# A change to a kernel

A Trainium2 kernel in raw Bass. Each change is traced through the code before it is run; then its result is given, and at the end why.

## The inputs

From the reference program:

~~~python
kernel_name = 'mk_seq_postln_d1_jaxref_r4_dfec09'
_drawn_inputs = setup_inputs
def setup_inputs(seed: int=0):
    np.random.seed(seed)
    _w = jnp.asarray
    def _L0_attn_setup():
        import jax, jax.numpy as jnp
        import numpy as np
        B, T, C = (4, 512, 256)
        NUM_HEADS = 16
        OUT_DIM = 256
        HEAD_DIM = OUT_DIM // NUM_HEADS
        key = jax.random.key(seed)
        kx, kk, kq, kv, kp = jax.random.split(key, 5)
        return {'x': jax.random.normal(kx, (B, T, C), dtype=jnp.float32), 'W_key': jax.random.normal(kk, (OUT_DIM, C), dtype=jnp.float32), 'W_query': jax.random.normal(kq, (OUT_DIM, C), dtype=jnp.float32), 'W_value': jax.random.normal(kv, (OUT_DIM, C), dtype=jnp.float32), 'W_proj': jax.random.normal(kp, (OUT_DIM, OUT_DIM), dtype=jnp.float32)}
    _L0_attn_in = _L0_attn_setup()
    def _L0_ffn_setup():
        import jax, jax.numpy as jnp
        import numpy as np
        DIM = 256
        NUM_EXPERTS = 8
        HIDDEN = 1024
        CAP_FACTOR = 2.0
        B, S = (4, 512)
        key = jax.random.key(seed)
        ks = jax.random.split(key, 6)
        scale_r = 1.0 / np.sqrt(DIM)
        scale_1 = 1.0 / np.sqrt(DIM)
        scale_2 = 1.0 / np.sqrt(HIDDEN)
        return {'x': jax.random.normal(ks[0], (B, S, DIM), dtype=jnp.float32), 'router_w': jax.random.uniform(ks[1], (NUM_EXPERTS, DIM), jnp.float32, -scale_r, scale_r), 'w1': jax.random.uniform(ks[2], (NUM_EXPERTS, DIM, HIDDEN), jnp.float32, -scale_1, scale_1), 'b1': jax.random.uniform(ks[3], (NUM_EXPERTS, HIDDEN), jnp.float32, -scale_1, scale_1), 'w2': jax.random.uniform(ks[4], (NUM_EXPERTS, HIDDEN, DIM), jnp.float32, -scale_2, scale_2), 'b2': jax.random.uniform(ks[5], (NUM_EXPERTS, DIM), jnp.float32, -scale_2, scale_2)}
    _L0_ffn_in = _L0_ffn_setup()
    _d = {'L0_attn_x': _L0_attn_in['x'], 'L0_attn_W_key': _L0_attn_in['W_key'], 'L0_attn_W_query': _L0_attn_in['W_query'], 'L0_attn_W_value': _L0_attn_in['W_value'], 'L0_attn_W_proj': _L0_attn_in['W_proj'], 'L0_ffn_router_w': _L0_ffn_in['router_w'], 'L0_ffn_w1': _L0_ffn_in['w1'], 'L0_ffn_b1': _L0_ffn_in['b1'], 'L0_ffn_w2': _L0_ffn_in['w2'], 'L0_ffn_b2': _L0_ffn_in['b2']}
    _x0 = _d['L0_attn_x']
    _d['L0_attn_x'] = jax.random.normal(jax.random.fold_in(jax.random.key(seed), 1), (8, 512, 256), dtype=_x0.dtype)
    del _x0
    return _d
def setup_inputs(seed=0):
    import zlib
    import numpy as np
    out = dict(_drawn_inputs(seed))
    spreads = {}
    factors = {'L0_ffn_b1': 8.0, 'L0_ffn_b2': 8.0}
    for name, (base, spread) in spreads.items():
        noise = np.random.default_rng([zlib.crc32(name.encode()), seed]).standard_normal(out[name].shape)
        drawn = base * np.exp(spread * noise) if base else spread * noise
        out[name] = jnp.asarray(drawn.astype(out[name].dtype))
    for name, factor in factors.items():
        out[name] = (out[name] * factor).astype(out[name].dtype)
    return out
~~~

## The kernel

This version passes the check below. Parts that the changes do not touch are left out, as marked.

~~~python
import numpy as np
import concourse.bass as bass
from concourse import mybir
from contextlib import ExitStack
F32 = mybir.dt.float32
F32R = mybir.dt.float32r
BF16 = mybir.dt.bfloat16
I32 = mybir.dt.int32
U32 = mybir.dt.uint32
ALU = mybir.AluOpType
ACT = mybir.ActivationFunctionType
AX = mybir.AxisListType
P = 128
B, T, C = 8, 512, 256
H, D = 16, 16
E, HID = 8, 1024
CAP = int(T * 2.0 / E) + 1
KC = C // P
TT = T // P
KH = HID // P
PAIRS = H // 2
GROUPS = H // 4
VW = 32
BIG_NEG = -1.0e30
EPS = 1e-5
S_SCALE = float(C) ** -1 * float(D) ** -0.5
O_SCALE = float(C) ** -0.5 * float(C) ** -0.5
K_PARTS = (0, 0, 1, 1, 0, 2)
Q_PARTS = (0, 1, 0, 1, 2, 0)
BLOCKS = len(K_PARTS) + len(Q_PARTS)
KQ = len(K_PARTS) * D
KM = KQ + 3
ST_UNITS = (((0, 0, 0),), ((0, 1, 0), (0, 3, 384)), ((0, 2, 0), (1, 2, 256)), ((1, 0, 0),), ((1, 1, 0), (1, 3, 384)))
UP = len(ST_UNITS)
ST_AT = {(h, kb): (u, c) for u, unit in enumerate(ST_UNITS) for h, kb, c in unit}
N_UNITS = [(qb, h - heads + 1, heads) for h in range(H) for qb, heads in ((3, 1), (2, 1), (1, 2), (0, 4)) if (h + 1) % heads == 0]
NU = len(N_UNITS)
N_QUARTER = NU // 4
ST_RING, N_RING, PT_RING = 2, 3, 4
STAGES = (
# ... lines 41 to 75 left out
SECOND_AT = (
# ... lines 77 to 83 left out
NAT_LEAD = 3
HH = H // 2
HALF = T // 2
B_AT = 64
EARLY = 6
ROUNDS = -(-CAP // 8)
PIECES = 4
CUT_AT = [(B - 1, 12 + 3 * piece) for piece in range(2 * PIECES)]
NEXT_CUT_AT, NEXT_LOW_AT = ((B, 1), (B, 12)), (B, 11)
PICK_AT = ((B - 2, 33), (B - 2, 35), (B, 3))
ROUND_AT = [(B - 1, place) for place in (11, 12, 14, 15, 17, 18, 20, 21, 23, 24, 26, 27, 29, 31, 33, 35, 37)]
STARTED = [(-2, stage, n) for stage in ("qk", "v", "stack") for n in range(4)]
STARTED += [(-1, stage, n) for stage in ("qk", "v") for n in range(4)]
STARTED += [(-1, "stack", 0), (-1, "nmcut", 0), (-1, "nm", 0)]
AV_PLACES = (4, 5, 6, 7)
BY_ACT = ("qk", "v", "nm", "ot")
BY_DVE = ("onorm", "proj", "pick", "picked")
def steps():
    for i in range(-3, B + 1):
        for g in range(4):
            nat_b, nat_0 = (4 * i + g + NAT_LEAD) // 4, (4 * i + g + NAT_LEAD) % 4 * N_QUARTER
            for k in range(10):
# ... lines 106 to 123 left out
                for gg, kk, stage, ahead, n in STAGES:
                    if (gg, kk) == (g, k) and 0 <= i + ahead < B and (i, stage, n) not in STARTED:
                        yield stage, i + ahead, n
                for gg, kk, stage, n in SECOND_AT:
# ... lines 128 to 146 left out
                if (i, place) == PICK_AT[2]:
                    yield "picked", 0, 0
                    yield "joined", 0, 0
                    yield "fetch", 0, 0
def numbers(stages):
    return {x: n for n, x in enumerate(x for x in steps() if x[0] in stages)}
def pick_round(nc, link, pool, best, at, r):
    src, eight = pool[r % 2], slice(8 * r, 8 * r + 8)
    link(nc.vector.max(best[:, eight], src[:, :]))
    link(nc.vector.max_index(at[:, eight], best[:, eight], src[:, :]))
    if r + 1 < ROUNDS:
        link(nc.vector.match_replace(pool[(r + 1) % 2][:, :], best[:, eight], src[:, :], -1.0))
def take_halves(nc, halves, scores, seqs):
    n = (seqs.stop - seqs.start) * E
    for half in range(2):
        yield nc.vector.tensor_copy(halves[:, :, half * B_AT:half * B_AT + n],
                                    scores[:, 2 * half:2 * half + 2, seqs, :].rearrange("p t b e -> p t (b e)"))
def put_halves(nc, ps, halves, n, ident):
    for t in range(2):
        ins = nc.tensor.transpose(ps[0:B_AT + n, t * P:(t + 1) * P], halves[:, t, 0:B_AT + n], ident[:, :])
    return ins
def turn_halves(nc, ps, best_f, best, n, ident):
    rows = B_AT + n
    for row, first, last, at in ((P, 0, 1, 0), (1, P, 0, 4 * n + B_AT)):
        for x, begin, col in ((best_f, first, 0), (best, first, n), (best, last, 3 * n), (best_f, last, 2 * n)):
            ins = nc.tensor.transpose(ps[0:row, at + col:at + col + rows], x[:, begin:begin + row], ident[0:rows, 0:rows])
    return ins
def piece_of(part, name, piece):
    if name == "w1":
        return part[:, piece * KC // PIECES, (piece % 2) * HID // 2:(piece % 2 + 1) * HID // 2]
    return part[:, piece * KH // PIECES:(piece + 1) * KH // PIECES, :]
def weight_parts(ahead, name, slot):
    m, n = (KC, HID) if name == "w1" else (KH, C)
    both = ahead[name][:, slot, :].bitcast(F32R).rearrange("p (i m n) -> p i m n", i=2, m=m)
    return both[:, 0, :, :], both[:, 1, :, :]
def attention(nc, block, both, ctx, xt_d, x_d, wqkv_d, wp_d, wpn_d, rw_d, x1_d, acc_d, ident, mirror, halves, scores, chosen, w1_d, w2_d, b1_d, ahead):
    def sb(name, shape, dt):
        return ctx.enter_context(nc.sbuf_tensor(name, shape, dt))
    def pb(name, shape, dt=F32):
        return ctx.enter_context(nc.psum_tensor(name, shape, dt))
    def sem(name):
        return both.enter_context(nc.semaphore(name))
# ... lines 189 to 293 left out
    part_d = nc.dram_tensor("part_d", [2, 2, 3, 2, P, T], BF16).ap()
# ... lines 295 to 297 left out
    def is_first(stage, b):
        return stage in ("qk", "v") and b == 0
    def stage_bank(stage, b, n):
        return st_ps[act_no[(stage, b, n)] % ST_RING] if is_first(stage, b) else stage_ps[turn_no[(stage, b, n)] % 2]
# ... lines 302 to 304 left out
        def store_rows(b):
            sp.wait_ge(x1_ready, TT * (b + 1))
            for dst in (x1_d, acc_d):
                sp.dma_start(dst[b * T:(b + 1) * T, :].rearrange("(t p) n -> p t n", p=P), res[:, b % 2, :, :]).then_inc(x1_out, 16)
        seen["store_rows"] = store_rows
        def load_xt(b):
            sp.dma_start(xt[:, :, :], xt_d[:, b * T:(b + 1) * T].rearrange("(k p) n -> p k n", p=P)).then_inc(xt_in, 16)
# ... lines 312 to 314 left out
        for stage, b, n in steps():
# ... lines 316 to 364 left out
    def _(pool):
        made = [0]
        def link(ins):
            made[0] += 1
            ins.then_inc(pool_step, 1)
            pool.wait_ge(pool_step, made[0])
# ... lines 371 to 385 left out
        for stage, b, n in steps():
# ... lines 387 to 421 left out
            elif stage == "cut" and b == 0:
# ... lines 423 to 426 left out
                nc.gpsimd.tensor_tensor(piece_of(lo, name, piece), piece_of(raw, name, piece),
                                        piece_of(hi, name, piece).bitcast(F32), ALU.subtract).then_inc(cut, 1)
            elif stage == "fetch":
                pool.wait_ge(dve_free, dve_no[("picked", 0, 0)] + 1)
                pool.wait_ge(x1_out, 32 * EARLY)
# ... lines 432 to 437 left out
        def finish_row(b, n):
            act.wait_ge(rstd_ready, b + 1)
            row = res[:, b % 2, n, :]
            nc.scalar.activation(row, row, ACT.Identity, bias=shift[:, n:n + 1], scale=rstd[:, n:n + 1]).then_inc(x1_ready, 1)
        def exponentials(b):
            act.wait_ge(lg_ready, b + 1)
            if b >= 1:
                act.wait_ge(scored, b)
            nc.scalar.activation(lge[:, :, :], lg[:, :, :], ACT.Exp).then_inc(lexp, 1)
        seen.update(finish_row=finish_row, exponentials=exponentials)
        for stage, b, n in steps():
# ... lines 449 to 520 left out
        def link(ins):
            made[0] += 1
            ins.then_inc(dve_step, 1)
            dve.wait_ge(dve_step, made[0])
# ... lines 525 to 528 left out
        def logits(b):
            u = scores[:, :, b, :]
            dve.wait_ge(dve_free, dve_no[("proj", b, TT - 1)] + 1)
            link(nc.vector.tensor_reduce(out=lmax[:, :], in_=u, axis=AX.X, op=ALU.max))
            if b >= 1:
                dve.wait_ge(lexp, b)
            link(nc.vector.tensor_tensor(lg[:, :, :], u, lmax[:, :].unsqueeze(2).to_broadcast([P, TT, E]), ALU.subtract))
            dve.wait_ge(rstd_ready, b + 1)
            nc.vector.tensor_tensor(lg[:, :, :], lg[:, :, :], rstd[:, :].unsqueeze(2).to_broadcast([P, TT, E]), ALU.mult).then_inc(lg_ready, 1)
        def shares(b):
            dve.wait_ge(lexp, b + 1)
            link(nc.vector.tensor_reduce(out=lsum[:, :], in_=lge[:, :, :], axis=AX.X, op=ALU.add))
            link(nc.vector.reciprocal(linv[:, :], lsum[:, :]))
            nc.vector.tensor_tensor(scores[:, :, b, :], lge[:, :, :], linv[:, :].unsqueeze(2).to_broadcast([P, TT, E]), ALU.mult).then_inc(scored, 1)
        seen.update(logits=logits, shares=shares)
        for stage, b, n in steps():
# ... lines 545 to 666 left out
        for stage, b, n in steps():
# ... lines 668 to 732 left out
                which, half_ = n % 2, n // 2
                pe.wait_ge(x_hi, b + 1)
                cols = slice(which * C + half_ * P, which * C + half_ * P + P)
                for at, (w, x) in enumerate(((w_hi, xt_hi), (w_lo, xt_hi), (w_hi, xt_lo))):
                    if at == 2:
                        pe.wait_ge(x_split, b + 1)
                    for k in range(KC):
                        ins = nc.tensor.matmul(ps[:, :], w[:, k, cols], x[:, k, :], start=at + k == 0, stop=at == 2 and k == KC - 1)
                ins.then_inc(act_ready, 1)
            elif stage == "v":
                if b == 0 and n == 0:
                    pe.wait_ge(rw_split, 1)
                toks = slice(n * P, (n + 1) * P)
                for at, (w, x) in enumerate(((w_hi, xt_hi), (w_hi, xt_lo), (w_lo, xt_hi))):
                    for k in range(KC):
                        ins = nc.tensor.matmul(ps[:, 0:C + E], x[:, k, toks], w[:, k, 2 * C:3 * C + E],
                                               start=at + k == 0, stop=at == 2 and k == KC - 1)
                ins.then_inc(act_ready, 1)
            elif stage == "centre":
                pe.wait_ge(rw_mean, 1)
                pe.wait_ge(rw_in, 16)
                for k in range(KC):
                    ins = nc.tensor.matmul(av_ps[:, 0:E], mean_of[:, :], rw[:, k, :], start=k == 0, stop=k == KC - 1)
                ins.then_inc(rw_mean, 1)
            elif stage == "fold":
                pe.wait_ge(wpn_in, 16)
                pe.wait_ge(rw_split, 1)
                for m in range(KC):
                    for k in range(KC):
                        ins = nc.tensor.matmul(av_ps[:, m * E:(m + 1) * E], wpn[:, k, m * P:(m + 1) * P], rw[:, k, :],
                                               start=k == 0, stop=k == KC - 1)
                ins.then_inc(rw_fold, 1)
            elif stage == "nm":
                pe.wait_ge(nm_parts, 2 * b + n + 1)
                for t in range(TT):
                    ins = nc.tensor.transpose(ps[:, :].bitcast(BF16)[0:3 * HH, t * P:(t + 1) * P], nm3[:, t, :, :].rearrange("p i h -> p (i h)"), ident_b[:, :])
                ins.then_inc(act_ready, 1)
            elif stage == "ot":
                pe.wait_ge(dve_free, dve_no[("onorm", b, 3)] + 1)
                for t in range(TT):
                    ins = nc.tensor.transpose(ps[:, t * P:(t + 1) * P], o_nat[:, t, n * P:(n + 1) * P], ident[:, :])
                ins.then_inc(act_ready, 1)
            elif stage == "proj":
                if b == 0 and n == 0:
                    pe.wait_ge(wp_in, 16)
                    pe.wait_ge(wp_ready, 1)
                pe.wait_ge(act_free, act_no[("ot", b, 1)] + 1)
                toks = slice(n * P, (n + 1) * P)
                for k in range(KC):
                    ins = nc.tensor.matmul(ps[:, 0:C + E], o_t[:, k, toks], wp[:, k, :], start=k == 0, stop=k == KC - 1)
                ins.then_inc(dve_ready, 1)
            elif stage == "pick":
                pe.wait_ge(scored, EARLY)
                pe.wait_ge(halved, 2)
                put_halves(nc, ps, halves, early, ident).then_inc(dve_ready, 1)
            elif stage == "picked":
                pe.wait_ge(best_ready, 1)
                turn_halves(nc, ps, best_f, best, early, ident).then_inc(dve_ready, 1)
            elif stage == "joined":
                pe.wait_ge(sides_in, 2)
                pe.wait_ge(bases, 3)
                nc.tensor.matmul(stage_bank("picked", b, n)[:, 0:2 * early], mirror[:, :], sides[:, 2 * early + B_AT:],
                                 start=True, stop=True).then_inc(mirrored, 1)
    return seen
LEFT = B
CHUNKS = ((0, 1, 2), (3, 4, 5), (6, 7, LEFT))
NC = len(CHUNKS)
LATE = B - EARLY
JOBS = [(0, 0), (0, 1), (1, 0), (1, 1), (0, 2), (1, 2)] + [(e, c) for e in range(2, E - 1) for c in range(NC)]
JOBS += [(E - 1, c) for c in (2, 0, 1)]
NQ = len(JOBS)
H_RING, Y_RING, TOK_RING, G_RING = 3, 2, 3, 3
TURN_AT, FETCH_AT = 6, 5
LO_BY_POOL = 2
PICKED_AT, JOINED_AT = (2, 1), (2, 2)
ROWS_AT, LAST_ROWS_AT = (-1, 3), (0, 1)
ROUNDS_IN = (3, 8, 6)
DOWN_AT = (2, 5, 8)
SHORT_DOWN_AT = (0, 1, 3)
def reach(tile):
    return EARLY * T if tile < EARLY else B * T
def rows_of(tile):
    return B if tile == LEFT else P
def job(q):
    e, c = JOBS[q]
    return e, CHUNKS[c], sum(rows_of(j) for j in CHUNKS[c])
FIRST_JOB = {e: min(q for q in range(NQ) if JOBS[q][0] == e) for e in range(E)}
LAST_JOB = {e: max(q for q in range(NQ) if JOBS[q][0] == e) for e in range(E)}
ON_CHIP = CHUNKS[JOBS[NQ - 1][1]]
FINISH = [((NQ - 2, 0), "load", 6), ((NQ - 2, 1), "load", 7), ((NQ - 2, 2), "norm", 6), ((NQ - 2, 4), "norm", 7)]
FINISH += [((NQ - 2, 8), "load", b) for b in (0, 1, 2) + ON_CHIP]
FINISH += [((NQ - 2, 8), "norm", 0), ((NQ - 2, 9), "norm", 1), ((NQ - 1, 4), "norm", 2)]
ON_CHIP_AT = [((NQ - 3, 1), "place", 0)] + [((NQ - 2, 2 + 2 * n), "spot", b) for n, b in enumerate(ON_CHIP)]
ON_CHIP_AT += [((NQ - 1, 7), "spread", ON_CHIP[0]), ((NQ - 1, 7), "norm", ON_CHIP[0])]
ON_CHIP_AT += [((NQ - 1, 8), stage, b) for b in ON_CHIP[1:] for stage in ("spread", "norm")]
NORMS = [b for _, stage, b in FINISH + ON_CHIP_AT if stage == "norm"]
FIN_NO = {b: n for n, b in enumerate(NORMS)}
FIN_OWN = 4
def low_at(stage, e, piece):
    if e == 1:
        return -1, 4 + piece
    q, m = cut_at("cut1" if stage == "low1" else "cut2", e)
    m += (2 if stage == "low1" else 3) + piece
    return q + m // (KH + 2), m % (KH + 2)
def cut_at(stage, e):
    if stage == "cut1":
        return FIRST_JOB[e] - 2, 1
    return max(FIRST_JOB[e] - 2, LAST_JOB[e - 2] + 1 if e >= 2 else 0), 4
def expert_steps():
    rounds = 0
    yield "turn", 0, 0
    yield "lastlog", 0, 0
    for q in range(-1, NQ):
        for m in range(KH + 2):
            if q + 1 < NQ and m < KH:
                yield "up", q + 1, m
            if (q, m) == ROWS_AT:
                yield "rows", 0, 0
            if (q, m) == LAST_ROWS_AT:
                yield "lastrows", 0, 0
            for e in range(2, E):
                for stage in ("cut1", "cut2"):
                    if (q, m) == cut_at(stage, e):
                        yield stage, e, 0
            if q + 1 < len(ROUNDS_IN) and (m + 1) * ROUNDS_IN[q + 1] // (KH + 1) > m * ROUNDS_IN[q + 1] // (KH + 1):
                yield "round", 0, rounds
                rounds += 1
            for at, stage, b in FINISH:
                if (q, m) == at:
                    yield stage, b, 0
            if (q, m) == PICKED_AT:
                yield "picked", 0, 0
            if (q, m) == JOINED_AT:
                yield "joined", 0, 0
            if m == (1 if q < 0 else TURN_AT + 2 if q + 2 == LAST_JOB[0] else TURN_AT) and q + 2 < NQ:
                yield "turn", q + 2, 0
            if m == FETCH_AT and TOK_RING <= q + 3 < NQ:
                yield "fetch", q + 3, 0
            down_at = SHORT_DOWN_AT if q == NQ - 2 else DOWN_AT
            if q >= 0 and m in down_at:
                yield "down", q, down_at.index(m)
            for at, stage, b in ON_CHIP_AT:
                if (q, m) == at:
                    yield stage, b, 0
            for e in range(1, E):
                for stage in ("low1", "low2") if e > 1 else ("low2",):
                    for piece in range(PIECES):
                        if (q, m) == low_at(stage, e, piece):
                            yield stage, e, piece
def adds_before():
    out = {}
    for q, (e, c) in enumerate(JOBS):
        for j in CHUNKS[c]:
            out[q, j] = {}
            for x in range(B + 1) if j == LEFT else (j, LEFT):
                adders = [JOBS[qq][0] for qq in range(q) if x in CHUNKS[JOBS[qq][1]]]
                out[q, j][x] = max([n + 1 for n, adder in enumerate(adders) if adder != e], default=0)
    return out
ADDS = adds_before()
def experts(nc, block, both, ctx, seen, x1_d, acc_d, w1_d, w2_d, b2_d, out_d, ident, mirror, halves, scores, chosen, ahead):
    def sb(name, shape, dt):
        return ctx.enter_context(nc.sbuf_tensor(name, shape, dt))
    def sem(name):
        return both.enter_context(nc.semaphore(name))
    late = LATE * E
    tok_no, gate, left_f, left_gate = (chosen[n] for n in ("tok_no", "gate", "left_f", "left_gate"))
    both_halves = B_AT + late
    row_pool = [sb(f"late_pool{n}", [both_halves, HALF], F32) for n in range(2)]
    best = sb("late_best", [both_halves, 8 * ROUNDS], F32)
    best_at = sb("late_best_at", [both_halves, 8 * ROUNDS], U32)
    best_f = sb("late_best_f", [both_halves, 8 * ROUNDS], F32)
    sides = sb("late_sides", [P, 4 * late + B_AT], F32)
    ends = sb("late_ends", [1, 4 * late + B_AT], F32)
    first_side = sb("late_first_side", [P, late], F32)
    no = sb("late_no", [P, late], F32)
    end_gate = sb("late_end_gate", [1, late], F32)
    end_side = sb("late_end_side", [1, late], F32)
    end_no = sb("late_end_no", [1, late], F32)
    base_i = sb("late_base_i", [P, LATE, E], I32)
    lbase_i = sb("lbase_i", [B, E], I32)
    left_no = sb("left_no", [B, E], U32)
    b1 = ahead["b1"]
    b2 = sb("b2", [P, E, C], F32)
    w1_raw, w2_raw = ahead["w1_raw"], ahead["w2_raw"]
    w1_hi, w1_lo = zip(*(weight_parts(ahead, "w1", slot) for slot in range(2)))
    w2_hi, w2_lo = zip(*(weight_parts(ahead, "w2", slot) for slot in range(2)))
    tok = [ahead["tok0"], ahead["tok1"]] + [sb(f"tok{n}", [P, 3, C], F32) for n in range(2, TOK_RING)]
    tt_hi = sb("tt_hi", [P, TOK_RING, KC, 3 * P], F32R)
    tt_lo = sb("tt_lo", [P, TOK_RING, KC, 3 * P], F32R)
    g = sb("g", [P, G_RING, 3 * P], F32)
    h_hi = sb("h_hi", [P, 2, KH, 3 * P], F32R)
    h_lo = sb("h_lo", [P, 2, KH, 3 * P], F32R)
    y = sb("y", [P, B + 1, C], F32)
    fin_own = sb("fin", [P, FIN_OWN, TT, C], F32)
    fin = [fin_own[:, n, :, :] for n in range(FIN_OWN)]
    for raw in (w1_raw[:, :, :].rearrange("p k n -> p (k n)"), w2_raw[:, :, :].rearrange("p m n -> p (m n)")):
        fin += [raw[:, n * TT * C:(n + 1) * TT * C].rearrange("p (t n) -> p t n", t=TT) for n in range(2)]
    stats2 = sb("stats2", [P, TT, 6], F32)
    mv2 = sb("mv2", [P, B, TT, 2], F32)
    ve2 = sb("ve2", [P, B, TT], F32)
    nmean = sb("nmean", [P, B, TT], F32)
    half2 = sb("half2", [P, TT], F32)
    rstd2 = sb("rstd2", [P, B, TT], F32)
    shift2 = sb("shift2", [P, B, TT], F32)
    place = sb("place", [P, T], F32)
    spot_no = sb("spot_no", [P, len(ON_CHIP)], F32)
    spots = [buf[:, :, :].rearrange("p a c -> p (a c)")[:, 0:T] for buf in tok]
    tp_ps = [ctx.enter_context(nc.psum_tensor(f"tp_ps{n}", [P, T], F32)) for n in range(KC)]
    h_ps = [ctx.enter_context(nc.psum_tensor(f"h_ps{n}", [P, T], F32)) for n in range(H_RING)]
    y_ps = [ctx.enter_context(nc.psum_tensor(f"y_ps{n}", [P, T], F32)) for n in range(Y_RING)]
    pick_ps = ctx.enter_context(nc.psum_tensor("pick_ps", [P, T], F32))
# ... lines 944 to 959 left out
    w1_cut, w2_cut = ahead["w1_cut"], ahead["w2_cut"]
    tok_in = [ahead["tok_in0"], ahead["tok_in1"]] + [sem(f"tok_in{n}") for n in range(2, TOK_RING)]
    tp_done = sem("tp_done")
    tp_hi = sem("tp_hi")
    tp_lo = sem("tp_lo")
    h_done = sem("h_done")
    g_done = sem("g_done")
    g_hi, g_lo = sem("g_hi"), sem("g_lo")
    y_done = sem("y_done")
    y_out = sem("y_out")
    y_ready = sem("y_ready")
    added = [sem(f"added{n}") for n in range(B + 1)]
    fin_in = [sem(f"fin_in{n}") for n in range(B)]
    fin_step = sem("fin_step")
    fin_var, fin_rstd, fin_done = sem("fin_var"), sem("fin_rstd"), sem("fin_done")
    fin_out = sem("fin_out")
    placed, spotted = sem("placed"), sem("spotted")
    spread_done, spread_in = sem("spread_done"), sem("spread_in")
    @block.sync
    def _(sp):
        def load_w1(e):
            sp.wait_ge(w1_cut, PIECES * e)
            sp.dma_start(w1_raw[:, :, :], w1_d[e].rearrange("(k p) n -> p k n", p=P)).then_inc(w1_in, 16)
        def load_w2(e):
            sp.wait_ge(w2_cut, PIECES * e)
            sp.dma_start(w2_raw[:, :, :], w2_d[e].rearrange("(k p) n -> p k n", p=P)).then_inc(w2_in, 16)
        sp.dma_start(b2[:, :, :], b2_d.rearrange("e c -> (e c)").rearrange("(o n) -> o n", o=1).to_broadcast([P, E * C])).then_inc(b2_in, 16)
        load_w1(2)
        for stage, q, n in expert_steps():
            if stage == "lastrows":
                seen["store_rows"](B - 1)
            elif stage == "low1" and n == PIECES - 1 and q + 1 < E:
                load_w1(q + 1)
            elif stage == "low2" and n == PIECES - 1 and q + 1 < E:
                load_w2(q + 1)
            elif stage == "load":
                at = FIN_NO[q]
                sp.wait_ge(added[q], 16 * (E - 1 if q in ON_CHIP else E))
                sp.wait_ge(added[LEFT], 16 * E)
                if at >= FIN_OWN:
                    sp.wait_ge(w1_cut, PIECES * E)
                    sp.wait_ge(w2_cut, PIECES * E)
                sp.dma_start(fin[at], acc_d[q * T:(q + 1) * T, :].rearrange("(t p) n -> p t n", p=P)).then_inc(fin_in[at], 16)
            elif stage == "joined":
                sp.wait_ge(left_out, 2)
                sp.dma_start(left_f[EARLY:B, :], end_no[:, :]).then_inc(left_in, 16)
                sp.dma_start(left_gate[EARLY:B, :], end_gate[:, :]).then_inc(left_in, 16)
        for half in range(2):
            rows = slice(half * TT // 2, (half + 1) * TT // 2)
            sp.wait_ge(fin_done, TT * (B - 1) + (half + 1) * TT // 2)
            sp.dma_start(out_d[NORMS[-1] * T:(NORMS[-1] + 1) * T, :].rearrange("(t p) n -> p t n", p=P)[:, rows, :],
                         fin[B - 1][:, rows, :]).then_inc(fin_out, 16)
        sp.wait_ge(fin_out, 16 * (B + 1))
    @block.gpsimd
    def _(pool):
        def choice(e, j):
            return left_no[:, e:e + 1] if j == LEFT else tok_no[:, j, e:e + 1]
        def gather(q):
            e, tiles, _ = job(q)
            if q >= TOK_RING:
                pool.wait_ge(tp_done, KC * (q - TOK_RING + 1))
            if LEFT in tiles:
                pool.wait_ge(picked, 2)
                pool.wait_ge(seen["x1_out"], 32 * B)
            for at, j in enumerate(tiles):
                nc.gpsimd.indirect_dma_start(tok[q % TOK_RING][0:rows_of(j), at, :], None, x1_d[0:reach(j), :],
                                             bass.IndirectOffsetOnAxis(ap=choice(e, j), axis=0)).then_inc(tok_in[q % TOK_RING], 16)
        nc.gpsimd.iota(base_i[:, :, :], pattern=[[T, LATE], [0, E]], base=EARLY * T + HALF, channel_multiplier=0).then_inc(bases, 1)
        nc.gpsimd.iota(lbase_i[:, :], pattern=[[0, E]], base=0, channel_multiplier=T).then_inc(bases, 1)
        nc.gpsimd.memset(half2[:, :], -0.5).then_inc(bases, 1)
        pool.wait_ge(seen["dve_free"], seen["dve_last"])
        gather(2)
        for stage, q, n in expert_steps():
            if stage == "fetch":
                gather(q)
            elif stage == "up" and q < LO_BY_POOL:
                _, _, cols = job(q)
                at = KH * q + n
                if q >= 2 and n == 0:
                    pool.wait_ge(y_done, 3 * (q - 1))
                pool.wait_ge(g_hi, at + 1)
                nc.gpsimd.tensor_tensor(h_lo[:, q % 2, n, 0:cols], g[:, at % G_RING, 0:cols],
                                        h_hi[:, q % 2, n, 0:cols].bitcast(F32), ALU.subtract).then_inc(g_lo, 1)
            elif stage == "place":
                nc.gpsimd.iota(place[:, :].bitcast(I32), pattern=[[1, T]], base=0, channel_multiplier=0).then_inc(placed, 1)
            elif stage == "down" and q < NQ - 1:
                e, tiles, _ = job(q)
                j = tiles[n]
                pool.wait_ge(y_ready, 3 * q + n + 1)
                for other, count in ADDS[q, j].items():
                    if count:
                        pool.wait_ge(added[other], 16 * count)
                nc.gpsimd.indirect_dma_start(acc_d[0:reach(j), :], bass.IndirectOffsetOnAxis(ap=choice(e, j), axis=0),
                                             y[0:rows_of(j), j, :], None, compute_op=ALU.add).then_inc(added[j], 16)
            elif stage == "norm":
                at = FIN_NO[q]
                pool.wait_ge(bases, 3)
                pool.wait_ge(fin_var, 2 * (at + 1))
                nc.gpsimd.tensor_tensor(rstd2[:, at, :], ve2[:, at, :], half2[:, :], ALU.pow).then_inc(fin_rstd, 1)
                pool.wait_ge(fin_rstd, 2 * at + 1)
                nc.gpsimd.tensor_tensor(shift2[:, at, :], nmean[:, at, :], rstd2[:, at, :], ALU.mult).then_inc(fin_rstd, 1)
    @block.scalar
    def _(act):
        for stage, q, n in expert_steps():
            if stage == "turn":
                _, _, cols = job(q)
                for k in range(KC):
                    act.wait_ge(tp_done, KC * q + k + 1)
                    if q >= TOK_RING:
                        act.wait_ge(h_done, KH * (q - TOK_RING + 1))
                    nc.scalar.activation(tt_hi[:, q % TOK_RING, k, 0:cols], tp_ps[k][:, 0:cols], ACT.Copy).then_inc(tp_hi, 1)
            elif stage == "up":
                e, _, cols = job(q)
                at = KH * q + n
                if at == 0:
                    act.wait_ge(ahead["b1_in"], 16)
                act.wait_ge(h_done, at + 1)
                if at >= G_RING:
                    act.wait_ge(g_lo, at - G_RING + 1)
                nc.scalar.activation(g[:, at % G_RING, 0:cols], h_ps[at % H_RING][:, 0:cols], ACT.Gelu,
                                     bias=b1[:, e, n:n + 1]).then_inc(g_done, 1)
                if q >= 2 and n == 0:
                    act.wait_ge(y_done, 3 * (q - 1))
                act.wait_ge(g_done, at + 1)
                nc.scalar.activation(h_hi[:, q % 2, n, 0:cols], g[:, at % G_RING, 0:cols], ACT.Copy).then_inc(g_hi, 1)
            elif stage in ("cut1", "cut2"):
                raw, hi, came, done = (w1_raw, w1_hi, w1_in, w1_top) if stage == "cut1" else (w2_raw, w2_hi, w2_in, w2_top)
                if q >= 2 and stage == "cut1":
                    act.wait_ge(h_done, KH * (LAST_JOB[q - 2] + 1))
                elif q >= 2:
                    act.wait_ge(y_done, 3 * (LAST_JOB[q - 2] + 1))
                act.wait_ge(came, 16 * (q + 1))
                nc.scalar.activation(hi[q % 2], raw[:, :, :], ACT.Copy).then_inc(done, PIECES)
            elif stage == "lastlog":
                seen["exponentials"](B - 1)
            elif stage == "lastrows":
                for t in range(TT):
                    seen["finish_row"](B - 1, t)
        def store(b, at):
            act.wait_ge(fin_done, TT * (at + 1))
            act.dma_start(out_d[b * T:(b + 1) * T, :].rearrange("(t p) n -> p t n", p=P), fin[at]).then_inc(fin_out, 16)
        for b, at in FIN_NO.items():
            act.wait_ge(fin_rstd, 2 * (at + 1))
            for t in range(TT):
                row = fin[at][:, t, :]
                total = spread_ps[-1][t // 2][:, t % 2 * C:(t % 2 + 1) * C] if b == ON_CHIP[-1] else row
                nc.scalar.activation(row, total, ACT.Identity, bias=shift2[:, at, t:t + 1], scale=rstd2[:, at, t:t + 1]).then_inc(fin_done, 1)
            if at:
                store(NORMS[at - 1], at - 1)
    @block.vector
    def _(dve):
        made = [0]
        def link(ins):
            made[0] += 1
            ins.then_inc(dve_step2, 1)
            dve.wait_ge(dve_step2, made[0])
        for stage, q, n in expert_steps():
            if stage == "turn":
                _, _, cols = job(q)
                for k in range(KC):
                    dve.wait_ge(tp_hi, KC * q + k + 1)
                    nc.vector.tensor_tensor(tt_lo[:, q % TOK_RING, k, 0:cols], tp_ps[k][:, 0:cols],
                                            tt_hi[:, q % TOK_RING, k, 0:cols].bitcast(F32), ALU.subtract).then_inc(tp_lo, 1)
            elif stage == "lastlog":
                seen["logits"](B - 1)
                seen["shares"](B - 1)
                dve.wait_ge(seen["scored"], B)
                for ins in take_halves(nc, halves, scores, slice(EARLY, B)):
                    ins.then_inc(halved, 1)
            elif stage == "round":
                if n == 0:
                    dve.wait_ge(rows_ready, 1)
                    nc.vector.tensor_copy(row_pool[0][:, :], pick_ps[0:both_halves, 0:HALF]).then_inc(rows_taken, 1)
                    dve.wait_ge(rows_taken, 1)
                pick_round(nc, link, row_pool, best, best_at, n)
                if n == ROUNDS - 1:
                    nc.vector.tensor_copy(best_f[:, :], best_at[:, :]).then_inc(best_ready, 1)
            elif stage == "picked":
                dve.wait_ge(best_t, 1)
                nc.vector.tensor_copy(sides[:, :], pick_ps[:, 0:4 * late + B_AT]).then_inc(sides_in, 1)
                nc.vector.tensor_copy(ends[:, :], pick_ps[0:1, 4 * late + B_AT:8 * late + 2 * B_AT]).then_inc(sides_in, 1)
            elif stage == "joined":
                second = [pick_ps[:, at * late:(at + 1) * late] for at in range(2)]
                dve.wait_ge(sides_in, 2)
                a_no, a_by, b_no, b_by = (ends[:, at:at + late] for at in (0, late, 2 * late + B_AT, 3 * late + B_AT))
                link(nc.vector.tensor_tensor(end_side[:, :], a_by, b_by, ALU.is_ge))
                nc.vector.tensor_tensor(end_gate[:, :], a_by, b_by, ALU.max).then_inc(left_out, 1)
                link(nc.vector.scalar_tensor_tensor(end_no[:, :], a_no, -float(HALF), b_no, ALU.add, ALU.subtract))
                link(nc.vector.tensor_tensor(end_no[:, :], end_no[:, :], end_side[:, :], ALU.mult))
                nc.vector.scalar_tensor_tensor(end_no[:, :], end_no[:, :], float(HALF), b_no, ALU.add, ALU.add).then_inc(left_out, 1)
                dve.wait_ge(mirrored, 1)
                link(nc.vector.tensor_tensor(first_side[:, :], sides[:, late:2 * late], second[1], ALU.is_ge))
                link(nc.vector.tensor_tensor(gate[:, EARLY:B, :].rearrange("p b e -> p (b e)"), sides[:, late:2 * late], second[1], ALU.max))
                link(nc.vector.scalar_tensor_tensor(no[:, :], sides[:, 0:late], -float(HALF), second[0], ALU.add, ALU.subtract))
                link(nc.vector.tensor_tensor(no[:, :], no[:, :], first_side[:, :], ALU.mult))
                link(nc.vector.tensor_tensor(no[:, :], no[:, :], second[0], ALU.add))
                nc.vector.tensor_tensor(tok_no[:, EARLY:B, :], no[:, :].rearrange("p (b e) -> p b e", b=LATE), base_i[:, :, :], ALU.add).then_inc(picked, 1)
                dve.wait_ge(left_in, 32)
                dve.wait_ge(seen["left_in"], 32)
                nc.vector.tensor_tensor(left_no[:, :], left_f[:, :], lbase_i[:, :], ALU.add).then_inc(picked, 1)
            elif stage in ("low1", "low2"):
                name, raw, hi, lo, top, done = (("w1", w1_raw, w1_hi, w1_lo, w1_top, w1_cut) if stage == "low1" else
                                                ("w2", w2_raw, w2_hi, w2_lo, w2_top, w2_cut))
                dve.wait_ge(top, PIECES * (q + 1))
                nc.vector.tensor_tensor(piece_of(lo[q % 2], name, n), piece_of(raw, name, n),
                                        piece_of(hi[q % 2], name, n).bitcast(F32), ALU.subtract).then_inc(done, 1)
            elif stage == "up" and q >= LO_BY_POOL:
                _, _, cols = job(q)
                at = KH * q + n
                if q >= 2 and n == 0:
                    dve.wait_ge(y_done, 3 * (q - 1))
                if q == LO_BY_POOL and n == 0:
                    dve.wait_ge(g_lo, at)
                dve.wait_ge(g_hi, at + 1)
                nc.vector.tensor_tensor(h_lo[:, q % 2, n, 0:cols], g[:, at % G_RING, 0:cols],
                                        h_hi[:, q % 2, n, 0:cols].bitcast(F32), ALU.subtract).then_inc(g_lo, 1)
            elif stage == "down":
                e, tiles, _ = job(q)
                j, at = tiles[n], 3 * q + n
                rows, before = rows_of(j), sum(j in CHUNKS[c] for _, c in JOBS[:q])
                dve.wait_ge(y_done, at + 1)
                if at == 0:
                    dve.wait_ge(b2_in, 16)
                if before:
                    dve.wait_ge(added[j], 16 * before)
                nc.vector.tensor_tensor(y[0:rows, j, :], y_ps[at % Y_RING][0:rows, 0:C], b2[0:rows, e, :], ALU.add).then_inc(y_out, 1)
                if q == NQ - 1:
                    continue
                dve.wait_ge(y_out, at + 1)
                by = left_gate[:, e:e + 1] if j == LEFT else gate[:, j, e:e + 1]
                nc.vector.tensor_scalar(y[0:rows, j, :], y[0:rows, j, :], by, None, ALU.mult).then_inc(y_ready, 1)
            elif stage == "spot":
                n, e = ON_CHIP.index(q), JOBS[NQ - 1][0]
                dve.wait_ge(tp_done, KC * NQ)
                if q == ON_CHIP[0]:
                    dve.wait_ge(placed, 1)
                    link(nc.vector.tensor_copy(place[:, :], place[:, :].bitcast(I32)))
                link(nc.vector.tensor_scalar_add(spot_no[:, n:n + 1], tok_no[:, q, e:e + 1], -float(q * T)))
                nc.vector.tensor_scalar(spots[n], place[:, :], spot_no[:, n:n + 1], gate[:, q, e:e + 1], ALU.is_equal, ALU.mult).then_inc(spotted, 1)
            elif stage == "spread" and q != ON_CHIP[-1]:
                n, at = ON_CHIP.index(q), FIN_NO[q]
                dve.wait_ge(fin_in[at], 16)
                for half in range(2):
                    rows = fin[at][:, 2 * half:2 * half + 2, :].rearrange("p t n -> p (t n)")
                    dve.wait_ge(spread_done, TT * n + 2 * half + 2)
                    nc.vector.tensor_tensor(rows, spread_ps[n][half][:, :], rows, ALU.add).then_inc(spread_in, 1)
            elif stage == "norm":
                at = FIN_NO[q]
                dve.wait_ge(fin_in[at], 16)
                if q in ON_CHIP[:-1]:
                    dve.wait_ge(spread_in, 2 * (ON_CHIP.index(q) + 1))
                for t in range(TT):
                    rows = fin[at][:, t, :]
                    if q == ON_CHIP[-1]:
                        dve.wait_ge(spread_done, TT * (len(ON_CHIP) - 1) + t // 2 * 2 + 2)
                        rows = spread_ps[-1][t // 2][:, t % 2 * C:(t % 2 + 1) * C]
                    nc.vector.bn_stats(stats2[:, t, :], rows).then_inc(fin_step, 1)
                dve.wait_ge(fin_step, 2 * TT * at + TT)
                for t in range(TT):
                    nc.vector.bn_aggr(mv2[:, at, t, :], stats2[:, t, :]).then_inc(fin_step, 1)
                dve.wait_ge(fin_step, 2 * TT * (at + 1))
                nc.vector.tensor_scalar_add(ve2[:, at, :], mv2[:, at, :, 1], EPS).then_inc(fin_var, 1)
                nc.vector.tensor_scalar_mul(nmean[:, at, :], mv2[:, at, :, 0], -1.0).then_inc(fin_var, 1)
    @block.tensor
    def _(pe):
        for stage, q, n in expert_steps():
            e, tiles, cols = job(q) if stage in ("turn", "up", "down") else (0, (), 0)
            if stage == "turn":
                pe.wait_ge(tok_in[q % TOK_RING], 48 * (q // TOK_RING + 1))
                for k in range(KC):
                    if q:
                        pe.wait_ge(tp_lo, KC * (q - 1) + k + 1)
                    for at, j in enumerate(tiles):
                        rows = rows_of(j)
                        ins = nc.tensor.transpose(tp_ps[k][:, at * P:at * P + rows], tok[q % TOK_RING][0:rows, at, k * P:(k + 1) * P],
                                                  ident[0:rows, 0:rows])
                    ins.then_inc(tp_done, 1)
            elif stage == "rows":
                pe.wait_ge(seen["dve_free"], seen["dve_last"])
                pe.wait_ge(seen["scored"], B)
                pe.wait_ge(halved, 2)
                put_halves(nc, pick_ps, halves, late, ident).then_inc(rows_ready, 1)
            elif stage == "picked":
                pe.wait_ge(best_ready, 1)
                turn_halves(nc, pick_ps, best_f, best, late, ident).then_inc(best_t, 1)
            elif stage == "joined":
                pe.wait_ge(sides_in, 2)
                nc.tensor.matmul(pick_ps[:, 0:2 * late], mirror[:, :], sides[:, 2 * late + B_AT:],
                                 start=True, stop=True).then_inc(mirrored, 1)
            elif stage == "up":
                at = KH * q + n
                if n == 0:
# ... lines 1252 to 1258 left out
                for i, (w, x, k) in enumerate(terms):
                    ins = nc.tensor.matmul(h_ps[at % H_RING][:, 0:cols], w[e % 2][:, k, units], x[:, q % TOK_RING, k, 0:cols],
                                           start=i == 0, stop=i == len(terms) - 1)
                ins.then_inc(h_done, 1)
            elif stage == "down":
                at, rows = 3 * q + n, rows_of(tiles[n])
                if n == 0:
                    pe.wait_ge(w2_cut, PIECES * (e + 1))
                    if q < NQ - 2:
                        pe.wait_ge(g_hi, KH * (q + 1))
                        pe.wait_ge(g_lo, KH * (q + 1))
                if at >= Y_RING:
                    pe.wait_ge(y_out, at - Y_RING + 1)
                toks = slice(n * P, n * P + rows)
                terms = [(x, w, m) for m in range(KH) for x, w in ((h_hi, w2_hi), (h_lo, w2_hi), (h_hi, w2_lo))]
                for i, (x, w, m) in enumerate(terms):
                    if n == 0 and q >= NQ - 2 and i % 3 == 0:
                        pe.wait_ge(g_hi, KH * q + m + 1)
                        pe.wait_ge(g_lo, KH * q + m + 1)
                    ins = nc.tensor.matmul(y_ps[at % Y_RING][0:rows, 0:C], x[:, q % 2, m, toks], w[e % 2][:, m, :],
                                           start=i == 0, stop=i == len(terms) - 1)
                ins.then_inc(y_done, 1)
            elif stage == "spread":
                n = ON_CHIP.index(q)
                if n == 0:
                    pe.wait_ge(tp_lo, KC * NQ)
                    pe.wait_ge(g_done, KH * NQ)
                    pe.wait_ge(picked, 2)
                pe.wait_ge(spotted, n + 1)
# ... lines 1288 to 1290 left out
                for t in range(TT):
# ... lines 1292 to 1294 left out
                    if t == 0:
                        pe.wait_ge(y_out, 3 * (NQ - 1) + n + 1)
                    nc.tensor.matmul(bank, spots[n][:, t * P:(t + 1) * P], y[:, q, :], start=not summed, stop=True).then_inc(spread_done, 1)
def build(nc, xt_d, x_d, wqkv_d, wp_d, wpn_d, rw_d, w1_d, b1_d, w2_d, b2_d, out_d):
    x1_d = nc.dram_tensor("x1", [B * T, C], F32).ap()
    acc_d = nc.dram_tensor("acc", [B * T, C], F32).ap()
    with ExitStack() as both:
        def sb(name, shape, dt):
            return both.enter_context(nc.sbuf_tensor(name, shape, dt))
# ... lines 1304 to 1313 left out
        ahead = {
# ... lines 1315 to 1321 left out
            "b1_in": both.enter_context(nc.semaphore("b1_in")),
            "w1_top": both.enter_context(nc.semaphore("w1_top")),
            "w2_top": both.enter_context(nc.semaphore("w2_top")),
            "w1_cut": both.enter_context(nc.semaphore("w1_cut")),
            "w2_cut": both.enter_context(nc.semaphore("w2_cut")),
            "w1_in": both.enter_context(nc.semaphore("w1_in")),
            "w2_in": both.enter_context(nc.semaphore("w2_in")),
            "tok_in0": both.enter_context(nc.semaphore("tok_in0")),
            "tok_in1": both.enter_context(nc.semaphore("tok_in1")),
# ... lines 1331 to 1336 left out
def kernel(L0_attn_x, L0_attn_W_key, L0_attn_W_query, L0_attn_W_value, L0_attn_W_proj,
# ... lines 1338 to 1356 left out
    args = [nc.dram_tensor(n, a.shape, mybir.dt.from_np(a.dtype), kind="ExternalInput").ap() for n, a in arrays.items()]
    out = nc.dram_tensor("out_0", (B * T, C), F32, kind="ExternalOutput").ap()
# ... lines 1359 to 1362 left out
~~~

## The check

Each version is built for the chip and then run in the instruction-level simulator with its race detector on. The run must end, and the outputs must be finite and agree with the reference within bounds. A version can fail by a data race, a semaphore race, a deadlock, NaN or inf, wrong values, a read of memory that it has not written, or a refusal by the build. The simulator fills memory that was never written with NaN and refuses most reads of bytes that still belong to an earlier tile.

## Change 1, to the kernel above

~~~diff
--- before.py
+++ after.py
@@ -803,10 +803,11 @@
 NQ = len(JOBS)
 H_RING, Y_RING, TOK_RING, G_RING = 3, 2, 3, 3
 TURN_AT, FETCH_AT = 6, 5
-LO_BY_POOL = 2
+LO_BY_POOL = (1, 2)
 PICKED_AT, JOINED_AT = (2, 1), (2, 2)
 ROWS_AT, LAST_ROWS_AT = (-1, 3), (0, 1)
-ROUNDS_IN = (3, 8, 6)
+FIRST_LEFT = 4
+ROUNDS_IN = (1, 8, 8)
 DOWN_AT = (2, 5, 8)
 SHORT_DOWN_AT = (0, 1, 3)
 def reach(tile):
@@ -866,7 +867,9 @@
                 yield "joined", 0, 0
             if m == (1 if q < 0 else TURN_AT + 2 if q + 2 == LAST_JOB[0] else TURN_AT) and q + 2 < NQ:
                 yield "turn", q + 2, 0
-            if m == FETCH_AT and TOK_RING <= q + 3 < NQ:
+            if (q, m) == JOINED_AT:
+                yield "fetch", FIRST_LEFT, 0
+            if m == FETCH_AT and TOK_RING <= q + 3 < NQ and q + 3 != FIRST_LEFT:
                 yield "fetch", q + 3, 0
             down_at = SHORT_DOWN_AT if q == NQ - 2 else DOWN_AT
             if q >= 0 and m in down_at:
@@ -1032,11 +1035,13 @@
         for stage, q, n in expert_steps():
             if stage == "fetch":
                 gather(q)
-            elif stage == "up" and q < LO_BY_POOL:
+            elif stage == "up" and q in LO_BY_POOL:
                 _, _, cols = job(q)
                 at = KH * q + n
                 if q >= 2 and n == 0:
                     pool.wait_ge(y_done, 3 * (q - 1))
+                if q == LO_BY_POOL[0] and n == 0:
+                    pool.wait_ge(g_lo, at)
                 pool.wait_ge(g_hi, at + 1)
                 nc.gpsimd.tensor_tensor(h_lo[:, q % 2, n, 0:cols], g[:, at % G_RING, 0:cols],
                                         h_hi[:, q % 2, n, 0:cols].bitcast(F32), ALU.subtract).then_inc(g_lo, 1)
@@ -1163,12 +1168,12 @@
                 dve.wait_ge(top, PIECES * (q + 1))
                 nc.vector.tensor_tensor(piece_of(lo[q % 2], name, n), piece_of(raw, name, n),
                                         piece_of(hi[q % 2], name, n).bitcast(F32), ALU.subtract).then_inc(done, 1)
-            elif stage == "up" and q >= LO_BY_POOL:
+            elif stage == "up" and q not in LO_BY_POOL:
                 _, _, cols = job(q)
                 at = KH * q + n
                 if q >= 2 and n == 0:
                     dve.wait_ge(y_done, 3 * (q - 1))
-                if q == LO_BY_POOL and n == 0:
+                if q == LO_BY_POOL[-1] + 1 and n == 0:
                     dve.wait_ge(g_lo, at)
                 dve.wait_ge(g_hi, at + 1)
                 nc.vector.tensor_tensor(h_lo[:, q % 2, n, 0:cols], g[:, at % G_RING, 0:cols],
~~~

### Trace

1. The diff, in order.
 - Constants: `LO_BY_POOL` goes from 2 to `(1, 2)`, `FIRST_LEFT = 4` is new, and `ROUNDS_IN` goes from (3, 8, 6) to (1, 8, 8). These touch who writes `h_lo` and increments `g_lo`, and where `pick_round` runs.
 - `expert_steps`: the "fetch" of job 4 moves from (1, 5) to JOINED_AT (2, 2). It touches tok slot 1 and `tok_in1`.
 - gpsimd "up": the test becomes membership, with a new wait `pool.wait_ge(g_lo, at)` for q = 1.
 - vector "up": the complement of that test, with the `g_lo` wait moved to q = 3.

2. Job table. JOBS has 6 + 15 + 3 = 24 entries: q0 (0,0), q1 (0,1), q2 (1,0), q3 (1,1), q4 (0,2), q5 (1,2). CHUNKS[2] holds LEFT, so job 4 is the first with LEFT and `FIRST_LEFT = 4` names it correctly. LAST_JOB[0] = 4.

3. Does the round split still yield 17? CAP = 129, so ROUNDS = 17, and 1 + 8 + 8 = 17. The condition is (m+1)·R//9 > m·R//9. For R = 1 only m = 8 meets it (9//9 = 1). For R = 8, m = 0 gives 0, m = 1..8 each step by one, and m = 9 gives 80//9 = 8, no step. Round 0 is at (-1,8), rounds 1..8 at (0,1..8), rounds 9..16 at (1,1..8). `n == ROUNDS - 1` is met at (1,8), and "picked" at (2,1) follows in the list.

4. Does round 0 still find its input? It waits `rows_ready` 1, incremented by PE at "rows" (-1,3). The move is to a later place. `pick_ps` is next written by `turn_halves` after `best_ready`, which follows round 16. The row_pool alternation depends on r alone, so it is unaffected.

5. Who writes `h_lo`? Job 0 (at 0..7): vector. Jobs 1 and 2 (at 8..23): gpsimd. Jobs 3 to 23: vector. The two tests are complements, so each n gets exactly one `g_lo` increment.

6. Can increments of `g_lo` from two engines mix? At the first handover, gpsimd q=1 n=0 has at = 8 and executes `pool.wait_ge(g_lo, at)`, so the first gpsimd increment follows all eight vector ones. At the second, vector q=3 n=0 has at = 24 and waits `g_lo` 24, which needs 8 + 16. Between them only one engine increments. ACT's wait at value at-2 therefore names one definite subtraction: at = 9 waits 7 (vector's n = 6), at = 11 waits 9 (gpsimd's first), at = 26 waits 24 (gpsimd's last).

7. Is the g ring safe? g[at%3] is rewritten by ACT only after `g_lo` reaches at-2, meaning the subtraction of at-3 completed. For at = 8 that is 6: vector's at = 5 read slot 2 and is done. For at = 24 that is 22: gpsimd's at = 21 is done.

8. Are the `h_lo` slots safe? Job 2 uses slot 0, last read by PE "down" 0. The formerly idle line `pool.wait_ge(y_done, 3 * (q - 1))` now runs with value 3, and all three downs of job 0 have then finished. The write after vector's old write is covered too, since PE's down 0 waited `g_lo` 8. Job 3, by vector in slot 1, waits `y_done` 6, and down 1 waited `g_lo` 16, which includes gpsimd's writes. ACT's `h_hi` slot rewrites carry the same `y_done` waits. Readers of job 2 wait `g_lo` 24.

9. Does vector's write for job 0 reach memory that attention still uses? `h_lo` comes from this phase's `ctx`, and build is partly left out, so reuse of addresses cannot be read off. What is printed: vector waits `g_hi` 1, which comes from ACT after `h_done` 1, which comes from a PE matmul issued after all of PE's attention work; PE completes matmuls in program order. For gpsimd, vector's own "lastlog" first waits `rstd_ready` 8. Vector also writes `tt_lo`, another tensor of this phase, earlier still at "turn" 0. The printed chain gives no unordered pair.

10. Is there a cycle from vector doing job 0? Vector's list in step -1 is: up 0,n at m, turn 1 at m = 1, low2 of expert 1 at m = 4..7, round 0 at m = 8. ACT at up 0,n waits `g_lo` n-2, from an earlier item. The turn 1 waits on `tp_hi` 3 and 4 come from the same item, with PE's turn 1 needing only `tp_lo` of turn 0. Low2 waits `w2_top` 8; no cut item for expert 1 exists in `expert_steps`, so it belongs to the earlier, partly unseen steps, ahead of ACT's work here. SP's load_w2(2) then waits `w2_cut` 8, supplied at (-1,7). All these waits point backward in the list.

11. gpsimd in steps 0 and 1. Step 0: up 1,n at m, down 0 at m = 2, 5, 8, fetch 3 at m = 5. The down waits `y_ready` 1, 2, 3, made by vector at the same items. Before down 0,0, gpsimd has finished up 1,0..2, so ACT can go on through at = 13 while it waits; PE's down 0 needs only `g_lo` 8. Step 1: up 2,0 waits `y_done` 3, from PE at (0,8), and nothing there waits for a later item.

12. Had fetch 4 stayed at (1,5), gpsimd would stop in `pool.wait_ge(picked, 2)` with up 2,6 and 2,7 unissued, while vector at (2,0) waits `g_lo` 24 ahead of "joined". In the new list fetch 4 is yielded after "joined" at (2,2), and all of up 2 ended by (1,7). Vector passes (2,0), does "picked" (2,1) and "joined" (2,2), and `picked` reaches 2. The `left_in` part needs SP's "joined", which waits `left_out` 2, given before vector's wait on `left_in`. The loop does not close.

13. Is job 4 fetched once and in time? `q + 3 != FIRST_LEFT` removes it at (1,5). Its gather waits `tp_done` 2·(4-3+1) = 4, turns 0 and 1, so slot 1 is free. PE's turn 4 is at m = TURN_AT + 2 of q = 2, (2,8), and waits `tok_in1` 96 = 48·2. Fetch 5 at (2,5) waits `tp_done` 6, from turn 2 at (0,6). Gather order stays 3, 4, 5. `seen["x1_out"]` 256 depends on "lastrows" (0,1), well before. Only gpsimd handles "fetch".

14. Within (2,2), down 2,0 comes after the fetch. Vector's down 2,0 waits `added[0]` 16, from gpsimd's scatter at (0,2), already issued. No scatter waits directly on gather 4's `tok_in1`.

15. Operand legality: both engines ran this same SBUF subtraction in the same form before, and gpsimd still touches no PSUM. The Trainium skill's SBUF page says a vector operation with two SBUF inputs and a gpsimd operation that reads SBUF block each other on the shared port, which costs time only. No tensor grows.

16. Weighing: no fault was found. The riskiest new access is gpsimd's `h_lo` slot 0 write for job 2, closed by `pool.wait_ge(y_done, 3 * (q - 1))`; the riskiest count is the shared `g_lo`, closed by the waits at 8 and 24. What remains is the unseen placement behind step 9. The forecast is a pass.

Verdict before the run: it passes the check (chance of passing: 89 in 100).

### Result

The version passed the check.

## Why change 1 passed

A near version deadlocked:

~~~text
DeadlockException: Deadlock detected!
simulate(): machine quiescent with 11 timeline(s) still parked — deadlock:
  Core 0: DVE waits for PL, PL waits for DVE.
  Core 0: DVE is stuck at I-10258 (EventSemaphore, just before kernel.py:1176): g_lo (Sem181) is 22 and must be >= 24. PL I-8174 (TensorTensor, kernel.py:1043) would add 1, but comes 9 instructions after I-8159, where PL is stuck; 169 more instructions would add to it.
  Core 0: PL is stuck at I-8159 (EventSemaphore, just before kernel.py:1025): picked (Sem172) is 0 and must be >= 2. DVE I-10287 (TensorTensor, kernel.py:1158) would add 1, but comes 16 instructions after I-10258, where DVE is stuck; 1 more instruction would add to it.
[cut]
~~~

From that version to this one:

~~~diff
--- before.py
+++ after.py
@@ -807,4 +807,5 @@
 PICKED_AT, JOINED_AT = (2, 1), (2, 2)
 ROWS_AT, LAST_ROWS_AT = (-1, 3), (0, 1)
+FIRST_LEFT = 4
 ROUNDS_IN = (1, 8, 8)
 DOWN_AT = (2, 5, 8)
@@ -867,5 +868,7 @@
             if m == (1 if q < 0 else TURN_AT + 2 if q + 2 == LAST_JOB[0] else TURN_AT) and q + 2 < NQ:
                 yield "turn", q + 2, 0
-            if m == FETCH_AT and TOK_RING <= q + 3 < NQ:
+            if (q, m) == JOINED_AT:
+                yield "fetch", FIRST_LEFT, 0
+            if m == FETCH_AT and TOK_RING <= q + 3 < NQ and q + 3 != FIRST_LEFT:
                 yield "fetch", q + 3, 0
             down_at = SHORT_DOWN_AT if q == NQ - 2 else DOWN_AT
~~~

The riskiest place is gpsimd's list around the gather of job 4. The change gives gpsimd the subtractions of jobs 1 and 2, and vector at (2,0), starting job 3, executes `dve.wait_ge(g_lo, at)` with at = 24. Job 4 is the first with LEFT, so its gather also executes `pool.wait_ge(picked, 2)`, and vector raises `picked` only in "joined" at (2,2).

The near version left fetch 4 at (1,5). Gpsimd then parked there after up 2,0 to 2,5, which is 8 + 8 + 6 = 22 increments. The message shows those numbers: `g_lo` is 22 and must be 24, `picked` is 0 and must be 2, with each missing increment behind the other engine's stuck wait.

This version yields `"fetch", FIRST_LEFT` when `(q, m) == JOINED_AT` and excludes it from the usual place. All of up 2 is issued by (1,7), and vector reaches "joined".

The rule comes from the code and the message: an engine queue stopped at a wait cannot issue the later instruction on which that wait's producer depends. In the original kernel gpsimd subtracted only for jobs 0 and 1, finished by (0,7), so parking at (1,5) withheld no `g_lo` increment. Sharing `g_lo` is kept ordered by the waits at 8 and 24.

The trace in hindsight. The forecast was right. Step 12 decided it and predicted the near version's deadlock exactly, with up 2,6 and 2,7 unissued.

Step 10 is false in "needing only `tp_lo` of turn 0": turn 1 also waits `tok_in1` at 48. Step 11 is false in "PE's down 0 needs only `g_lo` 8": it also waits `w2_cut` 4 and `g_hi` 8. Neither closes a cycle.

Step 9 rested on left-out lines of build and on the unprinted producer of `rstd_ready`; step 10 partly on unseen cuts for expert 1. The pass settles both for the simulator only; a chip run was not run.

To carry over. When work is moved onto an engine that also executes blocking gathers, list what that queue still owes after each blocking wait, and check that the wait's producer needs none of it first.
